# Reordered side-job schedule for the attention phase: earlier normalised-input and K jobs in the first pair, and a later output-weight transpose in the steady and last pairs

A Trainium2 kernel in raw Bass, reviewed for correctness before it was run.

## The reference

~~~python
import numpy as np
import jax
import jax.numpy as jnp
def _softmax(x, axis=-1):
    return jax.nn.softmax(x, axis=axis)
def _gelu(x):
    return jax.nn.gelu(x, approximate=True)
def _silu(x):
    return jax.nn.silu(x)
def _sigmoid(x):
    return jax.nn.sigmoid(x)
def _layernorm(x, axis=-1, eps=1e-05):
    m = jnp.mean(x, axis=axis, keepdims=True)
    v = jnp.var(x, axis=axis, keepdims=True)
    return (x - m) / jnp.sqrt(v + eps)
def _scatter_add(tgt, idx, src, axis=0):
    return tgt.at[idx].add(src)
def _segment_sum(src, seg, n):
    return jax.ops.segment_sum(src, seg, n)
kernel_name = 'mk_macaron_d1_jaxref_r8_7b8f40'
def setup_inputs(seed: int=0):
    np.random.seed(seed)
    _w = jnp.asarray
    def _L0_attn_setup():
        import jax, jax.numpy as jnp
        import numpy as np
        B, N, D = (2, 256, 128)
        H, DH = (16, 64)
        SOFTCLAMP = 50.0
        SCALE = DH ** (-0.5)
        key = jax.random.key(seed)
        ks = jax.random.split(key, 5)
        std = D ** (-0.5)
        return {'x': jax.random.normal(ks[0], (B, N, D), dtype=jnp.float32), 'Wq': jax.random.normal(ks[1], (H * DH, D), dtype=jnp.float32) * std, 'Wk': jax.random.normal(ks[2], (H * DH, D), dtype=jnp.float32) * std, 'Wv': jax.random.normal(ks[3], (H * DH, D), dtype=jnp.float32) * std, 'Wo': jax.random.normal(ks[4], (D, H * DH), dtype=jnp.float32) * std}
    _L0_attn_in = _L0_attn_setup()
    def _L0_ffn_setup():
        import jax, jax.numpy as jnp
        import numpy as np
        EPS = 1e-08
        def _ternary_linear(x, w):
            alpha = jnp.mean(jnp.abs(w))
            w_t = jnp.sign(w) * (jnp.abs(w) > 0.5 * alpha).astype(w.dtype)
            w_q = w + jax.lax.stop_gradient(w_t - w)
            d = x.shape[-1]
            rms = jnp.sqrt(jnp.sum(x * x, axis=-1, keepdims=True)) / jnp.sqrt(jnp.asarray(d, x.dtype))
            x_norm = x / (rms + EPS)
            return jnp.einsum('bsd,fd->bsf', x_norm, w_q)
        key = jax.random.key(seed)
        k1, k2, k3 = jax.random.split(key, 3)
        d_model, d_ff = (128, 512)
        B, S = (4, 512)
        x = jax.random.normal(k1, (B, S, d_model), dtype=jnp.float32)
        w_up = jax.random.normal(k2, (d_ff, d_model), dtype=jnp.float32) * 0.02
        w_down = jax.random.normal(k3, (d_model, d_ff), dtype=jnp.float32) * 0.02
        return {'x': x, 'w_up': w_up, 'w_down': w_down}
    _L0_ffn_in = _L0_ffn_setup()
    _d = {'L0_attn_x': _L0_attn_in['x'], 'L0_attn_Wq': _L0_attn_in['Wq'], 'L0_attn_Wk': _L0_attn_in['Wk'], 'L0_attn_Wv': _L0_attn_in['Wv'], 'L0_attn_Wo': _L0_attn_in['Wo'], 'L0_ffn_w_up': _L0_ffn_in['w_up'], 'L0_ffn_w_down': _L0_ffn_in['w_down']}
    _x0 = _d['L0_attn_x']
    _d['L0_attn_x'] = jax.random.normal(jax.random.fold_in(jax.random.key(seed), 1), (1, 2048, 128), dtype=_x0.dtype)
    del _x0
    return _d
def reference(L0_attn_x, L0_attn_Wq, L0_attn_Wk, L0_attn_Wv, L0_attn_Wo, L0_ffn_w_up, L0_ffn_w_down):
    def _L0_attn_ref(x, Wq, Wk, Wv, Wo):
        import jax, jax.numpy as jnp
        import numpy as np
        B, N, D = (2, 256, 128)
        H, DH = (16, 64)
        SOFTCLAMP = 50.0
        SCALE = DH ** (-0.5)
        b, n, _ = x.shape
        q = jnp.einsum('bnd,fd->bnf', x, Wq).reshape(b, n, H, DH).transpose(0, 2, 1, 3)
        k = jnp.einsum('bnd,fd->bnf', x, Wk).reshape(b, n, H, DH).transpose(0, 2, 1, 3)
        v = jnp.einsum('bnd,fd->bnf', x, Wv).reshape(b, n, H, DH).transpose(0, 2, 1, 3)
        sim = jnp.einsum('bhid,bhjd->bhij', q, k) * SCALE
        sim = SOFTCLAMP * jnp.tanh(sim / SOFTCLAMP)
        causal = jnp.tril(jnp.ones((n, n), dtype=bool))
        sim = jnp.where(causal, sim, jnp.finfo(sim.dtype).min)
        attn = jax.nn.softmax(sim, axis=-1)
        out = jnp.einsum('bhij,bhjd->bhid', attn, v)
        out = out.transpose(0, 2, 1, 3).reshape(b, n, H * DH)
        return jnp.einsum('bnf,df->bnd', out, Wo)
    def _L0_ffn_ref(x, w_up, w_down):
        import jax, jax.numpy as jnp
        import numpy as np
        EPS = 1e-08
        def _ternary_linear(x, w):
            alpha = jnp.mean(jnp.abs(w))
            w_t = jnp.sign(w) * (jnp.abs(w) > 0.5 * alpha).astype(w.dtype)
            w_q = w + jax.lax.stop_gradient(w_t - w)
            d = x.shape[-1]
            rms = jnp.sqrt(jnp.sum(x * x, axis=-1, keepdims=True)) / jnp.sqrt(jnp.asarray(d, x.dtype))
            x_norm = x / (rms + EPS)
            return jnp.einsum('bsd,fd->bsf', x_norm, w_q)
        h = jax.nn.gelu(_ternary_linear(x, w_up), approximate=False)
        return _ternary_linear(h, w_down)
    x = L0_attn_x
    x = x + 0.5 * _L0_ffn_ref(_layernorm(x, axis=-1), L0_ffn_w_up, L0_ffn_w_down)
    x = x + _L0_attn_ref(_layernorm(x, axis=-1), L0_attn_Wq, L0_attn_Wk, L0_attn_Wv, L0_attn_Wo)
    x = x + 0.5 * _L0_ffn_ref(_layernorm(x, axis=-1), L0_ffn_w_up, L0_ffn_w_down)
    return x
_drawn_inputs = setup_inputs
def setup_inputs(seed=0):
    import zlib
    import numpy as np
    out = dict(_drawn_inputs(seed))
    spreads = {}
    factors = {}
    for name, (base, spread) in spreads.items():
        noise = np.random.default_rng([zlib.crc32(name.encode()), seed]).standard_normal(out[name].shape)
        drawn = base * np.exp(spread * noise) if base else spread * noise
        out[name] = jnp.asarray(drawn.astype(out[name].dtype))
    for name, factor in factors.items():
        out[name] = (out[name] * factor).astype(out[name].dtype)
    return out
~~~

## The kernel before

This version passed the check below.

~~~python
from contextlib import ExitStack
import concourse.bass as bass
from concourse import mybir
ALU = mybir.AluOpType
ACT = mybir.ActivationFunctionType
F32 = mybir.dt.float32
F32R = mybir.dt.float32r
P = 128
CH = 512
TPC = CH // P
LEAD = 4
AHEAD = 2
PBUF = 5
ROT = 14
def causal_units(chunks):
    units = []
    for c in reversed(range(chunks)):
        units += [(c, TPC * c + k, P * k) for k in range(TPC)]
        units += [(c, jt, 0) for jt in reversed(range(TPC * c))]
    return units
def bass_macaron_block(nc: bass.Bass, x, wq, wk, wv, wo, w_up, w_down, out):
    _, N, D = x.shape
    F = w_up.shape[0]
    HDH = wq.shape[0]
    DH = 64
    PAIRS = HDH // P
    TILES = N // P
    CHUNKS = N // CH
    FT = F // P
    LN_EPS, RMS_EPS = 1e-5, 1e-8
    SOFTCLAMP = 50.0
    SCALE = DH ** -0.5
    assert D == P and N % CH == 0 and HDH % P == 0 and P == 2 * DH and F % P == 0 and CHUNKS == 4
    UNITS_OF = causal_units(CHUNKS)
    UNITS = len(UNITS_OF)
    first_unit = {c: min(u for u, x_ in enumerate(UNITS_OF) if x_[0] == c) for c in range(CHUNKS)}
    last_unit = {c: max(u for u, x_ in enumerate(UNITS_OF) if x_[0] == c) for c in range(CHUNKS)}
    rank = {c: CHUNKS - 1 - c for c in range(CHUNKS)}
    diag_rank = {}
    for u, (c, jt, _) in enumerate(UNITS_OF):
        if jt >= TPC * c:
            diag_rank[u] = len(diag_rank) + 1
    DIAGS = len(diag_rank)
    POOL_SUMS = (7, 9, 12, 14, 20, 22, 24, 26, 32, 34)
    JOBS = [
        (14, "WT", 0, 1), (15, "WoT", 0, 0), (16, "K", 3, 1), (18, "den", 3, 0), (19, "V", 3, 1), (21, "out", 3, 0),
        (22, "Q", 3, 1), (24, "K", 2, 1), (26, "V", 2, 1), (30, "den", 2, 0), (31, "K", 1, 1), (33, "out", 2, 0),
        (34, "V", 1, 1), (35, "Q", 2, 1), (37, "Q", 1, 1), (38, "den", 1, 0), (40, "K", 0, 1), (42, "den", 0, 0),
        (43, "out", 1, 0), (45, "V", 0, 1), (46, "out", 0, 0), (50, "Q", 0, 1),
    ]
    FIRST_JOBS = [(-1, "xa", 3, 0), (-1, "WT", 0, 0), (-1, "xa", 2, 0), (-1, "K", 3, 0), (-1, "Q", 3, 0),
                  (-1, "V", 3, 0), (-1, "K", 2, 0), (1, "xa", 1, 0), (2, "V", 2, 0), (3, "K", 1, 0), (4, "xa", 0, 0),
                  (6, "V", 1, 0), (7, "K", 0, 0), (9, "Q", 2, 0), (10, "V", 0, 0), (12, "Q", 1, 0), (13, "Q", 0, 0)]
    LAST_JOBS = [(15, "WoT", 0, 0), (18, "den", 3, 0), (21, "out", 3, 0), (24, "fin", 3, 0), (30, "den", 2, 0),
                 (33, "out", 2, 0), (36, "fin", 2, 0), (38, "den", 1, 0), (UNITS, "out", 1, 0), (UNITS, "den", 0, 0),
                 (UNITS, "fin", 1, 0), (UNITS, "out", 0, 0), (UNITS, "fin", 0, 0)]
    ORDER = list(reversed(range(CHUNKS)))
    CHAIN = {"K": 1, "Q": 1, "WT": 1, "den": 3}
    NJ, NFJ = len(JOBS), len(FIRST_JOBS)
    NC = sum(CHAIN.get(j[1], 0) for j in JOBS)
    NFC = sum(CHAIN.get(j[1], 0) for j in FIRST_JOBS)
    assert NJ % 2 == 0 and len(JOBS) == len(LAST_JOBS) + 9 and JOBS == sorted(JOBS, key=lambda j: j[0])
    with ExitStack() as ctx:
        def sb(name, shape, dt=F32):
            return ctx.enter_context(nc.sbuf_tensor(name, shape, dt))
        def sem(name):
            return ctx.enter_context(nc.semaphore(name))
        psum = ctx.enter_context(nc.psum_tensor("psum", [P, 8, CH], F32))
        ident = sb("ident", [P, P])
        ones = sb("ones", [P, P])
        causal = sb("causal", [P, 2, P])
        X = sb("X", [P, TILES, D])
        w_up_nat = sb("w_up_nat", [P, FT, D])
        w_dn_nat = sb("w_dn_nat", [P, F])
        tern_neg = sb("tern_neg", [P, F])
        w_up_t = sb("w_up_t", [P, F], F32R)
        w_dn_t = sb("w_dn_t", [P, FT, D], F32R)
        abs_sum = sb("abs_sum", [P, 2])
        thr = sb("thr", [P, 4])
        stats = sb("stats", [P, TILES, 6])
        mv = sb("mv", [P, TILES, 2])
        root_in = sb("root_in", [P, 2, TILES])
        root_out = sb("root_out", [P, 2, TILES])
        small = sb("small", [P, TILES])
        scale_t = sb("scale_t", [P, TILES])
        shift_t = sb("shift_t", [P, TILES])
        xn = sb("xn", [P, 4, TPC, D])
        xaT = sb("xaT", [P, N])
        yT = sb("yT", [P, N])
        Qs = sb("Qs", [P, 2, N], F32R)
        K1 = sb("K1", [P, 2, N], F32R)
        K2 = sb("K2", [P, 2, N], F32R)
        V = sb("V", [P, TILES, P])
        clamped = sb("clamped", [P, 2, 2, CH])
        probs = sb("probs", [P, PBUF, 2, CH])
        psums = sb("psums", [P, 2, 2, CH])
        den_t = sb("den_t", [P, CH])
        den_r = sb("den_r", [P, CH // 32])
        den_b = sb("den_b", [P, CH])
        rden = sb("rden", [P, CH])
        OT = sb("OT", [P, 2, CH])
        raw_qkv = sb("raw_qkv", [P, 3, D])
        raw_o = sb("raw_o", [P, P])
        WTh = sb("WTh", [P, 2, P], F32R)
        WTl = sb("WTl", [P, 2, P], F32R)
        WvT = sb("WvT", [P, P])
        xah = sb("xah", [P, N], F32R)
        xal = sb("xal", [P, N], F32R)
        WoT = sb("WoT", [P, D])
        xh = K1[:, 0, 0:2 * CH].rearrange("p (b n) -> p b n", b=2)
        xl = K1[:, 1, 0:2 * CH].rearrange("p (b n) -> p b n", b=2)
        hh, hl = ([T[:, part, :].rearrange("p (f n) -> p f n", f=FT) for T in (Qs, K2)] for part in range(2))
        h = probs[:, 0:4, :, :].rearrange("p a b n -> p (a b) n").rearrange("p (b f) n -> p b f n", b=2)
        hsq = [clamped[:, :, :, :].rearrange("p a b n -> p (a b) n"), psums[:, :, :, :].rearrange("p a b n -> p (a b) n")]
        consts_ready = sem("consts_ready")
        x_loaded = [sem(f"x_loaded{c}") for c in range(CHUNKS)]
        ffn_w_loaded = sem("ffn_w_loaded")
        vstep = sem("vstep")
        gstep = sem("gstep")
        abs_summed = sem("abs_summed")
        thr_summed = sem("thr_summed")
        tern_ready = sem("tern_ready")
        tern_turned = sem("tern_turned")
        tern_stored = sem("tern_stored")
        root_asked = sem("root_asked")
        root_done = sem("root_done")
        xn_ready = sem("xn_ready")
        xn_turned = sem("xn_turned")
        xh_ready = sem("xh_ready")
        xl_ready = sem("xl_ready")
        up_done = sem("up_done")
        gelu_done = sem("gelu_done")
        sq_done = sem("sq_done")
        h_split = sem("h_split")
        down_done = sem("down_done")
        ss_done = sem("ss_done")
        yT_stored = sem("yT_stored")
        y_turned = sem("y_turned")
        x_updated = sem("x_updated")
        yT_cleared = sem("yT_cleared")
        scale_ready = sem("scale_ready")
        xa_ready = sem("xa_ready")
        xah_stored = sem("xah_stored")
        xaT_stored = sem("xaT_stored")
        raw_loaded = sem("raw_loaded")
        raw_o_loaded = sem("raw_o_loaded")
        side_done = sem("side_done")
        side_taken = sem("side_taken")
        vchain = sem("vchain")
        k_swapped = sem("k_swapped")
        scored = sem("scored")
        clamp_done = sem("clamp_done")
        exp_done = sem("exp_done")
        masked = sem("masked")
        summed = sem("summed")
        pv_done = sem("pv_done")
        normed = sem("normed")
        out_stored = sem("out_stored")
        x_v = x[0].rearrange("(t p) d -> p t d", p=P)
        out_v = out[0].rearrange("(t p) d -> p t d", p=P)
        wqkv_rows = [w.rearrange("(a p) d -> a p d", p=P) for w in (wq, wk, wv)]
        wo_cols = wo.rearrange("d (a f) -> a d f", f=P)
        def S(slot):
            return psum[:, 2 * slot:2 * slot + 2, :]
        def O(q):
            return psum[:, 4 + q % 2, :]
        def side(i, first=False):
            return psum[:, 6 + (i if first else i + NFJ) % 2, :]
        Y_BANK, SS_BANK = psum[:, 6, :], psum[:, 7, :]
        block = ctx.enter_context(nc.Block())
        @block.sync
        def _(sp):
            for c in range(CHUNKS):
                sp.dma_start(X[:, TPC * c:TPC * (c + 1), :], x_v[:, TPC * c:TPC * (c + 1), :]).then_inc(x_loaded[c], 16)
            def load_qkv(pair):
                for i, w in enumerate(wqkv_rows):
                    sp.dma_start(raw_qkv[:, i, :], w[pair]).then_inc(raw_loaded, 16)
            def swap_k(pair, c, taken):
                sp.wait_ge(side_taken, taken)
                sp.wait_ge(k_swapped, (pair * CHUNKS + rank[c]) * 32)
                cols = slice(CH * c, CH * (c + 1))
                sp.dma_start(K2[DH:P, :, cols].bitcast(F32), K1[0:DH, :, cols].bitcast(F32)).then_inc(k_swapped, 16)
                sp.dma_start(K2[0:DH, :, cols].bitcast(F32), K1[DH:P, :, cols].bitcast(F32)).then_inc(k_swapped, 16)
            load_qkv(0)
            sp.dma_start(raw_o[:, :], wo_cols[0]).then_inc(raw_o_loaded, 16)
            for i, (_, kind, c, _) in enumerate(FIRST_JOBS):
                if kind == "K":
                    swap_k(0, c, i + 1)
            with sp.Fori(0, PAIRS - 1) as p:
                load_qkv(p + 1)
                for i, (_, kind, c, nxt) in enumerate(JOBS):
                    if kind == "K":
                        swap_k(p + 1, c, p * NJ + NFJ + i + 1)
                    if kind == "WoT":
                        sp.wait_ge(side_taken, p * NJ + NFJ + i + 1)
                        sp.dma_start(raw_o[:, :], wo_cols[p + 1]).then_inc(raw_o_loaded, 16)
            for r, c in enumerate(ORDER):
                sp.wait_ge(x_updated, CHUNKS + 1 + r)
                sp.dma_start(out_v[:, TPC * c:TPC * (c + 1), :], X[:, TPC * c:TPC * (c + 1), :]).then_inc(out_stored, 16)
            sp.wait_ge(out_stored, 16 * CHUNKS)
        @block.tensor
        def _(pe):
            pe.wait_ge(consts_ready, 3)
            pe.wait_ge(abs_summed, 4)
            pe.matmul(SS_BANK[:, 0:2], ones[:, :], abs_sum[:, :], start=True, stop=True).then_inc(thr_summed, 1)
            pe.wait_ge(tern_ready, 2)
            for f in range(FT):
                pe.transpose(psum[:, 0, P * f:P * (f + 1)], w_up_nat[:, f, :], ident[:, :])
            for f in range(FT):
                last = pe.transpose(psum[:, 1, P * f:P * (f + 1)], w_dn_nat[:, P * f:P * (f + 1)], ident[:, :])
            last.then_inc(tern_turned, 1)
            pe.wait_ge(tern_stored, 2)
            def turn_xn(n, free):
                pe.wait_ge(xn_ready, n + 1)
                if free is not None:
                    pe.wait_ge(*free)
                for t in range(TPC):
                    last = pe.transpose(psum[:, n % 2, P * t:P * (t + 1)], xn[:, n % 2, t, :], ident[:, :])
                last.then_inc(xn_turned, 1)
            def ffn(k):
                b = CHUNKS * k
                def turn(c):
                    n = b + c
                    turn_xn(n, (xl_ready, b + c - 1) if c >= 2 else None)
                turn(0)
                for c in range(CHUNKS):
                    if c + 1 < CHUNKS:
                        turn(c + 1)
                    pe.wait_ge(xl_ready, b + c + 1)
                    pe.wait_ge(xh_ready, b + c + 1)
                    for f in range(FT):
                        if c > 0:
                            pe.wait_ge(gelu_done, FT * (b + c - 1) + f + 1)
                        bank = psum[:, 2 + f, :]
                        w = w_up_t[:, P * f:P * (f + 1)]
                        pe.matmul(bank, w, xh[:, c % 2, :], start=True, stop=False)
                        pe.matmul(bank, w, xl[:, c % 2, :], start=False, stop=True).then_inc(up_done, 1)
                    if c > 0:
                        down(b, c - 1)
                    if c > 1:
                        sum_h(b, c - 2)
                down(b, CHUNKS - 1)
                sum_h(b, CHUNKS - 2)
                sum_h(b, CHUNKS - 1)
                for r in range(CHUNKS):
                    turn_y(b, r)
            def down(b, c):
                if c > 0:
                    pe.wait_ge(yT_stored, b + c)
                for f in range(FT):
                    pe.wait_ge(h_split, FT * (b + c) + f + 1)
                    w = w_dn_t[:, f, :]
                    pe.matmul(Y_BANK, w, hh[c % 2][:, f, :], start=(f == 0), stop=False)
                    last = pe.matmul(Y_BANK, w, hl[c % 2][:, f, :], start=False, stop=(f == FT - 1))
                last.then_inc(down_done, 1)
            def sum_h(b, c):
                pe.wait_ge(gstep, 3 * (b + c + 1))
                for t in range(TPC):
                    i = TPC * c + t
                    last = pe.matmul(SS_BANK[:, i:i + 1], hsq[c % 2][:, 0, P * t:P * (t + 1)], ones[:, 0:1],
                                     start=True, stop=True)
                last.then_inc(ss_done, 1)
            def turn_y(b, r):
                c = ORDER[r]
                pe.wait_ge(yT_stored, b + c + 1)
                if r >= 2:
                    pe.wait_ge(x_updated, b + r - 1)
                turn_tokens(psum[:, r % 2, :], c).then_inc(y_turned, 1)
            def turn_tokens(bank, c):
                for t in range(TPC):
                    last = pe.transpose(bank[:, P * t:P * (t + 1)],
                                        yT[:, CH * c + P * t:CH * c + P * (t + 1)], ident[:, :])
                return last
            ffn(0)
            def job(i_in, base, entry, pair, first=False):
                _, kind, c, _ = entry
                bank = side(i_in, first)
                cols = slice(CH * c, CH * (c + 1))
                if not first:
                    pe.wait_ge(side_taken, base + i_in - 1)
                elif i_in > 1:
                    pe.wait_ge(side_taken, i_in - 1)
                if kind in "KQ":
                    w = slice("QK".index(kind), "QK".index(kind) + 1)
                    pe.matmul(bank, WTh[:, w, :], xah[:, cols], start=True, stop=False)
                    pe.matmul(bank, WTh[:, w, :], xal[:, cols], start=False, stop=False)
                    last = pe.matmul(bank, WTl[:, w, :], xah[:, cols], start=False, stop=True)
                elif kind == "V":
                    for t in range(TPC):
                        a = CH * c + P * t
                        last = pe.matmul(bank[:, P * t:P * (t + 1)], xaT[:, a:a + P], WvT[:, :],
                                         start=True, stop=True)
                elif kind == "WT":
                    pe.wait_ge(raw_loaded, (pair + 1) * 48)
                    for i in range(3):
                        last = pe.transpose(bank[:, P * i:P * (i + 1)], raw_qkv[:, i, :], ident[:, :])
                elif kind == "WoT":
                    pe.wait_ge(raw_o_loaded, (pair + 1) * 16)
                    last = pe.transpose(bank[:, 0:P], raw_o[:, :], ident[:, :])
                elif kind == "xa":
                    pe.wait_ge(xa_ready, rank[c] + 1)
                    for t in range(TPC):
                        last = pe.transpose(bank[:, P * t:P * (t + 1)], xn[:, rank[c], t, :], ident[:, :])
                elif kind == "fin":
                    out_i = next(i for i, e in enumerate(LAST_JOBS) if e[1:3] == ("out", c))
                    pe.wait_ge(side_taken, base + out_i + 1)
                    last = turn_tokens(bank, c)
                elif kind == "den":
                    pe.wait_ge(summed, pair * UNITS + last_unit[c] + 1)
                    for a in range(2):
                        last = pe.matmul(bank[DH * a:DH * (a + 1), :], ones[:, 0:DH], psums[:, rank[c] % 2, a, :],
                                         start=True, stop=True)
                elif kind == "out":
                    pe.wait_ge(normed, pair * CHUNKS + rank[c] + 1)
                    last = pe.matmul(bank, WoT[:, :], OT[:, rank[c] % 2, :], start=True, stop=True)
                last.then_inc(side_done, 1)
            def first_use(jt, c):
                return jt % TPC == (0 if jt >= TPC * c else TPC - 1)
            def score(pair, u, need=None, fresh=False):
                c, jt, off = UNITS_OF[u]
                slot = u % 2
                if not (fresh and u < 2):
                    pe.wait_ge(clamp_done, pair * UNITS + u - 1)
                if need is not None:
                    pe.wait_ge(side_taken, need)
                if c == CHUNKS - 1 and first_use(jt, c):
                    pe.wait_ge(k_swapped, (pair * CHUNKS + rank[jt // TPC] + 1) * 32)
                for a in range(2):
                    o = S(slot)[:, a, off:CH]
                    q = Qs[:, a, CH * c + off:CH * (c + 1)]
                    pe.matmul(o, K1[:, a, P * jt:P * (jt + 1)], q, start=True, stop=False)
                    last = pe.matmul(o, K2[:, a, P * jt:P * (jt + 1)], q, start=False, stop=True)
                last.then_inc(scored, 1)
            def attend(pair, u, need=None, fresh=False):
                c, jt, off = UNITS_OF[u]
                first, last_one = u == first_unit[c], u == last_unit[c]
                if u in diag_rank:
                    pe.wait_ge(masked, pair * DIAGS + diag_rank[u])
                else:
                    pe.wait_ge(exp_done, pair * UNITS + u + 1)
                if first and not fresh and rank[c] != 1:
                    pe.wait_ge(normed, pair * CHUNKS + rank[c] - 1)
                if need is not None:
                    pe.wait_ge(side_taken, need)
                for a in range(2):
                    o = O(rank[c])[DH * a:DH * (a + 1), off:CH]
                    last = pe.matmul(o, V[:, jt, DH * a:DH * (a + 1)], probs[:, u % PBUF, a, off:CH],
                                     start=first, stop=last_one)
                last.then_inc(pv_done, 1)
            def two_slots(pair, s, jobs, base):
                now = [(i, e) for i, e in enumerate(jobs) if e[0] in (s, s + 1)]
                for i, e in now:
                    if e[1] == "den":
                        job(i, base, e, pair)
                for u in (s + LEAD, s + LEAD + 1):
                    if u < UNITS:
                        score(pair, u)
                    elif jobs is not LAST_JOBS:
                        score(pair + 1, u - UNITS)
                for i, e in now:
                    if e[1] != "den":
                        job(i, base, e, pair + 1 if e[3] else pair)
                for v in (s, s + 1):
                    attend(pair + v // UNITS, v % UNITS)
            def first_two_slots(s):
                for u in (s + LEAD, s + LEAD + 1):
                    score(0, u, score_needs(u), True)
                for i, e in enumerate(FIRST_JOBS):
                    if e[0] in (s, s + 1):
                        job(i, 0, e, 0, first=True)
                for v in (s, s + 1):
                    attend(0, v, after("V", UNITS_OF[v][1] // TPC), True)
            def after(kind, c):
                return 1 + next(i for i, e in enumerate(FIRST_JOBS) if e[1:3] == (kind, c))
            def score_needs(u):
                c, jt, _ = UNITS_OF[u]
                return max(after("K", jt // TPC), after("Q", c))
            for i, e in enumerate(FIRST_JOBS):
                if e[0] < 0:
                    job(i, 0, e, 0, first=True)
            for u in range(LEAD):
                score(0, u, score_needs(u), fresh=True)
            for s in range(0, ROT, 2):
                first_two_slots(s)
            with pe.Fori(0, PAIRS - 1) as p:
                for s in range(ROT, ROT + UNITS, 2):
                    two_slots(p, s, JOBS, p * NJ + NFJ)
            for s in range(ROT, UNITS, 2):
                two_slots(PAIRS - 1, s, LAST_JOBS, (PAIRS - 1) * NJ + NFJ)
            for i, e in enumerate(LAST_JOBS):
                if e[0] >= UNITS:
                    job(i, (PAIRS - 1) * NJ + NFJ, e, PAIRS - 1)
            ffn(1)
        @block.scalar
        def _(act):
            def roots(n):
                act.wait_ge(root_asked, n + 1)
                act.activation(root_out[:, :, :], root_in[:, :, :], ACT.Sqrt).then_inc(root_done, 1)
            def high_part(b, c):
                act.wait_ge(xn_turned, b + c + 1)
                if c >= 2:
                    act.wait_ge(up_done, FT * (b + c - 1))
                act.copy(xh[:, c % 2, :], psum[:, c % 2, :]).then_inc(xh_ready, 1)
            def ffn(k):
                b = CHUNKS * k
                high_part(b, 0)
                for c in range(CHUNKS):
                    if c + 1 < CHUNKS:
                        high_part(b, c + 1)
                    for f in range(FT):
                        act.wait_ge(up_done, FT * (b + c) + f + 1)
                        if c >= 2:
                            act.wait_ge(h_split, FT * (b + c - 2) + f + 1)
                            act.wait_ge(sq_done, FT * (b + c - 2) + f + 1)
                        act.activation(h[:, c % 2, f, :], psum[:, 2 + f, :], ACT.Gelu).then_inc(gelu_done, 1)
                    if c > 0:
                        store_y(b, c - 1)
                    for f in range(FT):
                        act.wait_ge(gelu_done, FT * (b + c) + f + 1)
                        if c >= 2 and f == 0:
                            act.wait_ge(ss_done, b + c - 1)
                        o = hsq[c % 2][:, f, :]
                        act.activation(o, h[:, c % 2, f, :], ACT.Square).then_inc(sq_done, 1)
                store_y(b, CHUNKS - 1)
            def store_y(b, c):
                act.wait_ge(down_done, b + c + 1)
                act.copy(yT[:, CH * c:CH * (c + 1)], Y_BANK).then_inc(yT_stored, 1)
            act.dma_start(w_up_nat[:, :, :], w_up.rearrange("(t p) d -> p t d", p=P)).then_inc(ffn_w_loaded, 16)
            act.dma_start(w_dn_nat[:, :], w_down).then_inc(ffn_w_loaded, 16)
            roots(0)
            ffn(0)
            roots(1)
            roots(2)
            def normalise_xa(r):
                act.wait_ge(scale_ready, 1)
                for t in range(TPC):
                    i = TPC * ORDER[r] + t
                    ins = act.activation(xn[:, r, t, :], X[:, i, :], ACT.Identity, bias=shift_t[:, i:i + 1],
                                         scale=scale_t[:, i:i + 1])
                ins.then_inc(xa_ready, 1)
            def store_xa(r):
                i = next(i for i, e in enumerate(FIRST_JOBS) if e[1:3] == ("xa", ORDER[r]))
                cols = slice(CH * ORDER[r], CH * (ORDER[r] + 1))
                act.wait_ge(side_done, i + 1)
                act.copy(xah[:, cols], side(i, True)).then_inc(xah_stored, 1)
                act.copy(xaT[:, cols], side(i, True)).then_inc(xaT_stored, 1)
            normalise_xa(0)
            normalise_xa(1)
            store_xa(0)
            normalise_xa(2)
            store_xa(1)
            def clamp(pair, u, fresh=False):
                c, jt, off = UNITS_OF[u]
                act.wait_ge(scored, pair * UNITS + u + 1)
                if not (fresh and u < 2):
                    act.wait_ge(exp_done, pair * UNITS + u - 1)
                act.activation(clamped[:, u % 2, :, off:CH], S(u % 2)[:, :, off:CH], ACT.Tanh,
                               scale=SCALE / SOFTCLAMP).then_inc(clamp_done, 1)
            def exps(pair, u, fresh=False):
                c, jt, off = UNITS_OF[u]
                act.wait_ge(clamp_done, pair * UNITS + u + 1)
                if not (fresh and u < PBUF):
                    act.wait_ge(pv_done, pair * UNITS + u + 1 - PBUF)
                    act.wait_ge(summed, pair * UNITS + u + 1 - PBUF)
                act.activation(probs[:, u % PBUF, :, off:CH], clamped[:, u % 2, :, off:CH], ACT.Exp,
                               scale=SOFTCLAMP).then_inc(exp_done, 1)
            def slot(pair, s, fresh=False, last=False):
                if s + 1 < UNITS:
                    clamp(pair, s + 1, fresh)
                elif not last:
                    clamp(pair + 1, s + 1 - UNITS)
                exps(pair + s // UNITS, s % UNITS, fresh)
            clamp(0, 0, True)
            for s in range(ROT):
                slot(0, s, True)
                if s == 0:
                    normalise_xa(3)
                elif s == 2:
                    store_xa(2)
                elif s == 6:
                    store_xa(3)
            with act.Fori(0, PAIRS - 1) as p:
                for s in range(ROT, ROT + UNITS):
                    slot(p, s)
            for s in range(ROT, UNITS):
                slot(PAIRS - 1, s, last=True)
            roots(3)
            ffn(1)
            roots(4)
        @block.gpsimd
        def _(pool):
            pool.memset(ones[:, :], 1.0).then_inc(consts_ready, 1)
            pool.memset(ident[:, :], 0.0).then_inc(consts_ready, 1)
            pool.wait_ge(consts_ready, 2)
            pool.affine_select(out=ident[:, :], in_=ident[:, :], pattern=[[-1, P]], compare_op=ALU.not_equal,
                               fill=1.0, base=0, channel_multiplier=1).then_inc(consts_ready, 1)
            pool.memset(causal[:, :, :], 1.0).then_inc(consts_ready, 1)
            pool.wait_ge(consts_ready, 4)
            pool.affine_select(out=causal[:, :, :], in_=causal[:, :, :], pattern=[[0, 2], [1, P]],
                               compare_op=ALU.is_ge, fill=0.0, base=0, channel_multiplier=-1).then_inc(consts_ready, 1)
            pool.wait_ge(consts_ready, 5)
            def sum_squares(k):
                for c in range(CHUNKS):
                    n = CHUNKS * k + c
                    sq = hsq[c % 2]
                    pool.wait_ge(sq_done, FT * (n + 1))
                    pool.tensor_tensor(sq[:, 0, :], sq[:, 0, :], sq[:, 1, :], ALU.add).then_inc(gstep, 1)
                    pool.tensor_tensor(sq[:, 2, :], sq[:, 2, :], sq[:, 3, :], ALU.add).then_inc(gstep, 1)
                    pool.wait_ge(gstep, 3 * n + 2)
                    pool.tensor_tensor(sq[:, 0, :], sq[:, 0, :], sq[:, 2, :], ALU.add).then_inc(gstep, 1)
            def mask(pair, u):
                c, jt, off = UNITS_OF[u]
                pool.wait_ge(exp_done, pair * UNITS + u + 1)
                tile = probs[:, u % PBUF, :, off:off + P]
                pool.tensor_tensor(tile, tile, causal[:, :, :], ALU.mult).then_inc(masked, 1)
            def add_probs(pair, u):
                c = UNITS_OF[u][0]
                pool.wait_ge(exp_done, pair * UNITS + u + 1)
                pool.wait_ge(summed, pair * UNITS + u)
                total = psums[:, rank[c] % 2, :, :]
                pool.tensor_tensor(total, total, probs[:, u % PBUF, :, :], ALU.add).then_inc(summed, 1)
            sum_squares(0)
            def slot(pair, u):
                if u in diag_rank:
                    mask(pair, u)
                if u in POOL_SUMS:
                    add_probs(pair, u)
            for s in range(ROT):
                slot(0, s)
            with pool.Fori(0, PAIRS - 1) as p:
                for s in range(ROT, ROT + UNITS):
                    slot(p + s // UNITS, s % UNITS)
            for s in range(ROT, UNITS):
                slot(PAIRS - 1, s)
            sum_squares(1)
        @block.vector
        def _(dve):
            steps = [0]
            def step(ins):
                steps[0] += 1
                ins.then_inc(vstep, 1)
                dve.wait_ge(vstep, steps[0])
            def ternary():
                dve.wait_ge(ffn_w_loaded, 32)
                w_up_flat = w_up_nat[:, :, :].rearrange("p t d -> p (t d)")
                for i, w in enumerate((w_up_flat, w_dn_nat[:, :])):
                    dve.scalar_tensor_tensor(tern_neg[:, :], w, -1.0, w, ALU.mult, ALU.max).then_inc(abs_summed, 1)
                    dve.wait_ge(abs_summed, 2 * i + 1)
                    dve.tensor_reduce(abs_sum[:, i:i + 1], tern_neg[:, :], mybir.AxisListType.X,
                                      ALU.add).then_inc(abs_summed, 1)
                    dve.wait_ge(abs_summed, 2 * i + 2)
                dve.wait_ge(thr_summed, 1)
                dve.tensor_scalar(thr[:, 0:2], SS_BANK[:, 0:2], 0.5 / (F * D), None, ALU.mult)
                step(dve.tensor_scalar(thr[:, 2:4], SS_BANK[:, 0:2], -0.5 / (F * D), None, ALU.mult))
                for i, w in enumerate((w_up_flat, w_dn_nat[:, :])):
                    step(dve.tensor_scalar(tern_neg[:, :], w, thr[:, 2 + i:3 + i], None, ALU.is_lt))
                    dve.scalar_tensor_tensor(w, w, thr[:, i:i + 1], tern_neg[:, :], ALU.is_gt,
                                             ALU.subtract).then_inc(tern_ready, 1)
                    dve.wait_ge(tern_ready, i + 1)
                dve.wait_ge(tern_turned, 1)
                dve.tensor_copy(w_up_t[:, :], psum[:, 0, :]).then_inc(tern_stored, 1)
                dve.tensor_copy(w_dn_t[:, :, :].rearrange("p t d -> p (t d)"), psum[:, 1, :]).then_inc(tern_stored, 1)
                dve.memset(yT[:, :], 0.0).then_inc(yT_cleared, 1)
            def statistics(c):
                for t in range(TPC * c, TPC * (c + 1)):
                    ins = dve.bn_stats(stats[:, t, :], X[:, t, :])
                step(ins)
                for t in range(TPC * c, TPC * (c + 1)):
                    ins = dve.bn_aggr(mv[:, t, :], stats[:, t, :])
                step(ins)
            def norm_scale(n, with_rms):
                step(dve.tensor_scalar(root_in[:, 0, :], mv[:, :, 1], LN_EPS, None, ALU.add))
                if with_rms:
                    step(dve.reciprocal(small[:, :], root_in[:, 0, :]))
                    ins = dve.tensor_tensor(root_in[:, 1, :], small[:, :], mv[:, :, 1], ALU.mult)
                else:
                    ins = dve.tensor_copy(root_in[:, 1, :], root_in[:, 0, :])
                ins.then_inc(root_asked, 1)
                if n == 0:
                    ternary()
                dve.wait_ge(root_done, n + 1)
                if with_rms:
                    step(dve.scalar_tensor_tensor(small[:, :], root_out[:, 1, :], RMS_EPS, root_out[:, 0, :],
                                                  ALU.add, ALU.mult))
                    step(dve.reciprocal(scale_t[:, :], small[:, :]))
                else:
                    step(dve.reciprocal(scale_t[:, :], root_out[:, 0, :]))
            def normalise(n, c):
                if n >= 2:
                    dve.wait_ge(xn_turned, n - 1)
                for t in range(TPC):
                    i = TPC * c + t
                    ins = dve.tensor_scalar(xn[:, n % 2, t, :], X[:, i, :], mv[:, i, 0:1], scale_t[:, i:i + 1],
                                            ALU.subtract, ALU.mult)
                ins.then_inc(xn_ready, 1)
            def low_part(b, c):
                dve.wait_ge(xh_ready, b + c + 1)
                if c >= 2:
                    dve.wait_ge(up_done, FT * (b + c - 1))
                dve.tensor_tensor(xl[:, c % 2, :], psum[:, c % 2, :], xh[:, c % 2, :].bitcast(F32),
                                  ALU.subtract).then_inc(xl_ready, 1)
            def ffn(k, n_root):
                b = CHUNKS * k
                normalise(b, 0)
                normalise(b + 1, 1)
                low_part(b, 0)
                for c in range(CHUNKS):
                    if c + 1 < CHUNKS:
                        low_part(b, c + 1)
                    if c + 2 < CHUNKS:
                        normalise(b + c + 2, c + 2)
                    if c > 0:
                        dve.wait_ge(down_done, b + c)
                    for f in range(FT):
                        dve.wait_ge(gelu_done, FT * (b + c) + f + 1)
                        step(dve.tensor_copy(hh[c % 2][:, f, :], h[:, c % 2, f, :]))
                        dve.tensor_tensor(hl[c % 2][:, f, :], h[:, c % 2, f, :], hh[c % 2][:, f, :].bitcast(F32),
                                          ALU.subtract).then_inc(h_split, 1)
                dve.wait_ge(ss_done, b + CHUNKS)
                dve.tensor_scalar(root_in[:, 0, :], SS_BANK[:, 0:TILES], 1.0 / F, None,
                                  ALU.mult).then_inc(root_asked, 1)
                dve.wait_ge(root_done, n_root + 1)
                step(dve.tensor_scalar(small[:, :], root_out[:, 0, :], RMS_EPS, 2.0, ALU.add, ALU.mult))
                step(dve.reciprocal(scale_t[:, :], small[:, :]))
                for r, c in enumerate(ORDER):
                    dve.wait_ge(y_turned, b + r + 1)
                    for t in range(TPC):
                        i = TPC * c + t
                        ins = dve.scalar_tensor_tensor(X[:, i, :], psum[:, r % 2, P * t:P * (t + 1)],
                                                       scale_t[:, i:i + 1], X[:, i, :], ALU.mult, ALU.add)
                    ins.then_inc(x_updated, 1)
                    if k == 0:
                        dve.wait_ge(x_updated, r + 1)
                        statistics(c)
            for c in range(CHUNKS):
                dve.wait_ge(x_loaded[c], 16)
                statistics(c)
            norm_scale(0, True)
            ffn(0, 1)
            norm_scale(2, False)
            dve.wait_ge(vstep, steps[0])
            dve.scalar_tensor_tensor(shift_t[:, :], mv[:, :, 0], -1.0, scale_t[:, :], ALU.mult,
                                     ALU.mult).then_inc(scale_ready, 1)
            dve.memset(yT[:, :], 0.0).then_inc(yT_cleared, 1)
            def split(bank, c, T, chain):
                cols = slice(CH * c, CH * (c + 1))
                lo, hi = slice(0, DH), slice(DH, P)
                dve.tensor_copy(T[lo, 0, cols], bank[lo, :])
                dve.tensor_copy(T[hi, 1, cols], bank[hi, :]).then_inc(vchain, 1)
                dve.wait_ge(vchain, chain + 1)
                dve.tensor_tensor(T[hi, 0, cols], bank[lo, :], T[lo, 0, cols].bitcast(F32), ALU.subtract)
                return dve.tensor_tensor(T[lo, 1, cols], bank[hi, :], T[hi, 1, cols].bitcast(F32), ALU.subtract)
            def last_use(pair, units):
                return (pair - 1) * UNITS + units
            def take(i, base, entry, pair, chain, first=False):
                _, kind, c, _ = entry
                bank = side(i, first)
                cols = slice(CH * c, CH * (c + 1))
                dve.wait_ge(side_done, base + i + 1)
                if kind == "K":
                    if not first:
                        dve.wait_ge(scored, last_use(pair, first_unit[c] + TPC))
                    split(bank, c, K1, chain).then_inc(side_taken, 1)
                elif kind == "Q":
                    if not first:
                        dve.wait_ge(scored, last_use(pair, last_unit[c] + 1))
                    split(bank, c, Qs, chain).then_inc(side_taken, 1)
                elif kind == "V":
                    if not first:
                        dve.wait_ge(pv_done, last_use(pair, first_unit[c] + TPC))
                    dve.tensor_copy(V[:, TPC * c:TPC * (c + 1), :].rearrange("p t f -> p (t f)"),
                                    bank).then_inc(side_taken, 1)
                elif kind == "WT":
                    qk = bank[:, 0:2 * P].rearrange("p (i f) -> p i f", i=2)
                    dve.tensor_copy(WTh[:, :, :], qk).then_inc(vchain, 1)
                    dve.tensor_copy(WvT[:, :], bank[:, 2 * P:3 * P])
                    dve.wait_ge(vchain, chain + 1)
                    dve.tensor_tensor(WTl[:, :, :], qk, WTh[:, :, :].bitcast(F32), ALU.subtract).then_inc(side_taken, 1)
                elif kind == "xa":
                    dve.wait_ge(xah_stored, rank[c] + 1)
                    dve.wait_ge(xaT_stored, rank[c] + 1)
                    dve.tensor_tensor(xal[:, cols], bank, xah[:, cols].bitcast(F32), ALU.subtract).then_inc(side_taken, 1)
                elif kind == "fin":
                    x_c = X[:, TPC * c:TPC * (c + 1), :].rearrange("p t d -> p (t d)")
                    dve.tensor_tensor(x_c, bank, x_c, ALU.add).then_inc(side_taken, 1)
                    dve.wait_ge(side_taken, base + i + 1)
                    statistics(c)
                elif kind == "WoT":
                    dve.tensor_copy(WoT[:, :], bank[:, 0:P]).then_inc(side_taken, 1)
                elif kind == "den":
                    dve.transpose(den_t[:, :], bank).then_inc(side_taken, 1)
                    dve.wait_ge(side_taken, base + i + 1)
                    own = den_t[:, :].rearrange("p (b k) -> p b k", k=32)
                    dve.reciprocal(den_r[:, :], own[:, :, 0]).then_inc(vchain, 1)
                    dve.wait_ge(vchain, chain + 1)
                    dve.tensor_copy(den_b[:, :].rearrange("p (b k) -> p b k", k=32),
                                    den_r[:, :].unsqueeze(2).broadcast_to([P, CH // 32, 32])).then_inc(vchain, 1)
                    dve.wait_ge(vchain, chain + 2)
                    dve.transpose(rden[:, :], den_b[:, :]).then_inc(vchain, 1)
                    dve.wait_ge(vchain, chain + 3)
                    dve.wait_ge(pv_done, pair * UNITS + last_unit[c] + 1)
                    dve.tensor_tensor(OT[:, rank[c] % 2, :], O(rank[c]), rden[:, :], ALU.mult).then_inc(normed, 1)
                elif kind == "out":
                    dve.tensor_tensor(yT[:, cols], bank, yT[:, cols], ALU.add).then_inc(side_taken, 1)
            def add_probs(pair, u):
                c, jt, off = UNITS_OF[u]
                if u in POOL_SUMS:
                    return
                if u in diag_rank:
                    dve.wait_ge(masked, pair * DIAGS + diag_rank[u])
                else:
                    dve.wait_ge(exp_done, pair * UNITS + u + 1)
                dve.wait_ge(summed, pair * UNITS + u)
                total = psums[:, rank[c] % 2, :, off:CH]
                new = probs[:, u % PBUF, :, off:CH]
                if u == first_unit[c]:
                    dve.tensor_copy(total, new).then_inc(summed, 1)
                else:
                    dve.tensor_tensor(total, total, new, ALU.add).then_inc(summed, 1)
            def chain_before(jobs, i):
                return sum(CHAIN.get(e[1], 0) for e in jobs[:i])
            def slot(pair, s, jobs, base, chain):
                for i, e in enumerate(jobs):
                    if e[0] == s:
                        take(i, base, e, pair + 1 if e[3] else pair, chain + chain_before(jobs, i))
                u = s + AHEAD
                if u < UNITS:
                    add_probs(pair, u)
                elif jobs is not LAST_JOBS:
                    add_probs(pair + 1, u - UNITS)
            for s in range(-1, ROT):
                for i, e in enumerate(FIRST_JOBS):
                    if e[0] == s:
                        take(i, 0, e, 0, chain_before(FIRST_JOBS, i), first=True)
                if s == -1:
                    for u in range(AHEAD):
                        add_probs(0, u)
                else:
                    add_probs(0, s + AHEAD)
            with dve.Fori(0, PAIRS - 1) as p:
                for s in range(ROT, ROT + UNITS):
                    slot(p, s, JOBS, p * NJ + NFJ, p * NC + NFC)
            for s in range(ROT, UNITS + ROT):
                slot(PAIRS - 1, s, LAST_JOBS, (PAIRS - 1) * NJ + NFJ, (PAIRS - 1) * NC + NFC)
            norm_scale(3, True)
            ffn(1, 4)
_INS = ["L0_attn_x", "L0_attn_Wq", "L0_attn_Wk", "L0_attn_Wv", "L0_attn_Wo", "L0_ffn_w_up", "L0_ffn_w_down"]
def kernel(**inputs):
    import numpy as _np
    import concourse.bacc as _bacc
    from concourse import mybir as _mybir
    from concourse.bass_utils import run_bass_kernel_spmd as _run
    nc = _bacc.Bacc("TRN2", target_bir_lowering=False, num_devices=1)
    arrays, args = {}, []
    for name in _INS:
        a = _np.ascontiguousarray(inputs[name])
        arrays[f"in_{name}_dram"] = a
        args.append(nc.dram_tensor(f"in_{name}_dram", a.shape, _mybir.dt.from_np(a.dtype), kind="ExternalInput").ap())
    shape = tuple(inputs["L0_attn_x"].shape)
    args.append(nc.dram_tensor("out_0_dram", shape, _mybir.dt.float32, kind="ExternalOutput").ap())
    bass_macaron_block(nc, *args)
    r = _run(nc, [arrays], core_ids=[0])
    return r.results[0]["out_0_dram"]
~~~

## The change

The attention phase interleaves small side jobs (projections, weight transposes, denominators, output products) with the score/attend stream, through two alternating PSUM banks. The change brings the last two normalised-input chunks and the K projections forward in the first pair, so scores against older key chunks find their operands ready. ScalarE normalises chunk 0 and stores chunk 1 before its first clamp instead of between softmax slots. In the steady and last pairs the Wo transpose moves to slot 17, so the next pair's first K projection directly follows the weight transpose.

~~~diff
--- before.py
+++ after.py
@@ -42,17 +42,17 @@
             diag_rank[u] = len(diag_rank) + 1
     DIAGS = len(diag_rank)
     POOL_SUMS = (7, 9, 12, 14, 20, 22, 24, 26, 32, 34)
     JOBS = [
-        (14, "WT", 0, 1), (15, "WoT", 0, 0), (16, "K", 3, 1), (18, "den", 3, 0), (19, "V", 3, 1), (21, "out", 3, 0),
+        (14, "WT", 0, 1), (16, "K", 3, 1), (17, "WoT", 0, 0), (18, "den", 3, 0), (19, "V", 3, 1), (21, "out", 3, 0),
         (22, "Q", 3, 1), (24, "K", 2, 1), (26, "V", 2, 1), (30, "den", 2, 0), (31, "K", 1, 1), (33, "out", 2, 0),
         (34, "V", 1, 1), (35, "Q", 2, 1), (37, "Q", 1, 1), (38, "den", 1, 0), (40, "K", 0, 1), (42, "den", 0, 0),
         (43, "out", 1, 0), (45, "V", 0, 1), (46, "out", 0, 0), (50, "Q", 0, 1),
     ]
     FIRST_JOBS = [(-1, "xa", 3, 0), (-1, "WT", 0, 0), (-1, "xa", 2, 0), (-1, "K", 3, 0), (-1, "Q", 3, 0),
-                  (-1, "V", 3, 0), (-1, "K", 2, 0), (1, "xa", 1, 0), (2, "V", 2, 0), (3, "K", 1, 0), (4, "xa", 0, 0),
-                  (6, "V", 1, 0), (7, "K", 0, 0), (9, "Q", 2, 0), (10, "V", 0, 0), (12, "Q", 1, 0), (13, "Q", 0, 0)]
-    LAST_JOBS = [(15, "WoT", 0, 0), (18, "den", 3, 0), (21, "out", 3, 0), (24, "fin", 3, 0), (30, "den", 2, 0),
+                  (-1, "K", 2, 0), (-1, "xa", 1, 0), (-1, "V", 3, 0), (-1, "K", 1, 0), (0, "xa", 0, 0),
+                  (2, "V", 2, 0), (3, "K", 0, 0), (6, "V", 1, 0), (9, "Q", 2, 0), (10, "V", 0, 0), (12, "Q", 1, 0), (13, "Q", 0, 0)]
+    LAST_JOBS = [(17, "WoT", 0, 0), (18, "den", 3, 0), (21, "out", 3, 0), (24, "fin", 3, 0), (30, "den", 2, 0),
                  (33, "out", 2, 0), (36, "fin", 2, 0), (38, "den", 1, 0), (UNITS, "out", 1, 0), (UNITS, "den", 0, 0),
                  (UNITS, "fin", 1, 0), (UNITS, "out", 0, 0), (UNITS, "fin", 0, 0)]
     ORDER = list(reversed(range(CHUNKS)))
     CHAIN = {"K": 1, "Q": 1, "WT": 1, "den": 3}
@@ -448,8 +448,10 @@
             normalise_xa(1)
             store_xa(0)
             normalise_xa(2)
             store_xa(1)
+            normalise_xa(3)
+            store_xa(2)
             def clamp(pair, u, fresh=False):
                 c, jt, off = UNITS_OF[u]
                 act.wait_ge(scored, pair * UNITS + u + 1)
                 if not (fresh and u < 2):
@@ -472,13 +474,9 @@
                 exps(pair + s // UNITS, s % UNITS, fresh)
             clamp(0, 0, True)
             for s in range(ROT):
                 slot(0, s, True)
-                if s == 0:
-                    normalise_xa(3)
-                elif s == 2:
-                    store_xa(2)
-                elif s == 6:
+                if s == 2:
                     store_xa(3)
             with act.Fori(0, PAIRS - 1) as p:
                 for s in range(ROT, ROT + UNITS):
                     slot(p, s)
~~~

## The check

The check is the build for the chip, then a run in the instruction-level simulator with its race detector on. The run must end, and the outputs must be finite and agree with the reference within bounds. The ways it can end:

A. it passes
B. a data race: two accesses to the same memory (SBUF, PSUM or DRAM) that nothing orders, a PSUM bank conflict among them
C. a semaphore race: a wait that different increments can meet, or an increment or clear that is not ordered with a wait and can change what the wait sees
D. deadlock or hang: instructions wait on each other for ever, whether the build finds the cycle, the simulator stops, or the run times out
E. NaN or inf turns up in an output or on the way
F. wrong values: finite, but they differ from the reference by more than the check allows
G. a read of memory that was never written or still holds another tile's data, or an access out of bounds
H. the build refuses the kernel: no space, an operand or instruction that the hardware rules do not allow, or a check of the builder such as low-precision accumulation
I. the chip stops the program with an error

## The review, before the run

Sizes: UNITS = 40, PAIRS = 8, NFJ = 17, NJ = 22 and LAST_JOBS has 13 entries, so the asserts hold (22 is even, 22 = 13 + 9, JOBS is sorted by slot).

**Side-bank protocol.** Job i uses bank 6 or 7 by parity. PE waits for `side_taken` at `base + i_in - 1`, so jobs up to i-2 are taken. This frees the bank. It also covers operands that the take of a job at least two places earlier writes before it increments `side_taken`, but not those made by the job directly before.

**FIRST_JOBS, new order:** xa3(0), WT(1), xa2(2), K3(3), Q3(4), K2(5), xa1(6), V3(7), K1(8), xa0(9), V2(10), K0(11), V1(12), Q2(13), V0(14), Q1(15), Q0(16).
- K3 waits for 2, which covers xa3 and WT.
- K2 waits for 4, which covers xa2.
- K1 waits for 7, which just covers xa1.
- K0 waits for 10, which just covers xa0.
- `score_needs` and `after` are computed from the list, so the score and attend waits follow the new order.

**ScalarE order.** `store_xa(2)` before the first clamp waits for `side_done` >= 7. PE reaches that using `xa_ready` >= 3 and `side_taken` >= 5, with no score in between. `store_xa(3)` after slot 2 waits for `side_done` >= 10. PE first issues scores 4 and 5, which need `clamp_done` 3 and 4, and `clamp(0, 3)` is in slot 2. DVE waits in its slot 0 for that store, and ScalarE needs no `summed` before exps(5). There is no cycle.

**Buffers.** `normalise_xa(3)` writes `xn[:, 3]`, which nothing else uses, and X is final at `scale_ready`. DVE reads an xa bank only after `xah_stored` and `xaT_stored`, so the two engines do not meet in one PSUM bank.

**SP and chains.** K swaps keep the order 3, 2, 1, 0, so the `k_swapped` counts hold. The `raw_o` reload still follows WoT's take. `vchain` offsets come from list order, which matches DVE's order.

**JOBS, new order:** WT(0), K3(1), WoT(2), den3(3), V3(4), out3(5), and so on.
- WoT is safe: out3 waits for base+4, and the previous pair's out0 was read long before.
- V3 waits for base+3, so WvT is covered.
- K3 is the doubtful place. It multiplies by `WTh[:, w, :]` and `WTl[:, w, :]`, which DVE writes in `take` for WT, ending with side count base+1. K3 is now index 1, so PE waits only for base + 1 - 1 = base. That count is reached by the previous pair's Q0. Before the change K3 was index 2 and waited for base+1.

**Can another chain order WT's take before K3?** After issuing WT, PE waits for `exp_done` 15 and 16 in attend 14 and 15, and for `clamp_done` 19 and 20 in scores 20 and 21. `clamp_done` 20 puts ScalarE past exps(17), which needs `pv_done` >= 13 and `summed` >= 13.

The thirteenth sum is GpSimd's unit 12. It depends on DVE's unit 11, issued in DVE slot 9. WT's take is in DVE slot 14, before unit 16's sum, so `summed` would have to reach 17 to imply it. Attend 14 and 15 need neither `masked` nor `normed`, and scores 20 and 21 need no `k_swapped`. WoT does wait for base+1, but PE issues it after K3.

So the DVE writes of WTh and WTl and the PE reads are unordered in every steady trip. In simulated time DVE probably finishes first, because ScalarE still has two slots to run, so the numbers may be right. A detector that follows required increments would still report the pair. If PE did win, K would be projected with the previous pair's weights: finite but wrong.

Dtypes, shapes and numerics are untouched.

Least trust: `(14, "WT", 0, 1), (16, "K", 3, 1)` as neighbours under `pe.wait_ge(side_taken, base + i_in - 1)`.

A 0.11, B 0.81, C 0.02, D 0.02, E 0.005, F 0.02, G 0.005, H 0.005, I 0.005.

Forecast: B.

## The result

The version failed with a data race.

~~~text
RaceCondition: Single-core race (core 0)
READ(WTh) without proper synchronization with prior op WRITE(WTh) which is DVE instruction #214, but this READ is only synchronized with DVE instructions through #212.
Prior Instruction I-3161 : DVE TensorCopy wait:S[side_done]>=R[DVE_tmp_3158] out=[dt.float32r@WTh_set:[[256, 128], [1, 256]]] in=[dt.float32@psum_set+3584:[[4096, 128], [1, 256]]]  update:S[vchain]++1
Current Instruction I-639 :  PE Matmult wait:S[side_taken]>=R[PE_tmp_636] out=[dt.float32@psum_set+3072:[[4096, 128], [1, 512]]] in=[dt.float32r@xah_set+1536:[[2048, 128], [1, 512]], dt.float32r@WTh_set+128:[[256, 128], [1, 128]]] start_tensor_calc=True stop_tensor_calc=False tile_size=(128, 128) tile_position=(0, 0) 
~~~

## The repair

A later version passed the same check. Against the failing version:

~~~diff
--- before.py
+++ after.py
@@ -43,7 +43,7 @@
     DIAGS = len(diag_rank)
     POOL_SUMS = (7, 9, 12, 14, 20, 22, 24, 26, 32, 34)
     JOBS = [
-        (14, "WT", 0, 1), (16, "K", 3, 1), (17, "WoT", 0, 0), (18, "den", 3, 0), (19, "V", 3, 1), (21, "out", 3, 0),
+        (14, "WT", 0, 1), (16, "WoT", 0, 0), (17, "K", 3, 1), (18, "den", 3, 0), (19, "V", 3, 1), (21, "out", 3, 0),
         (22, "Q", 3, 1), (24, "K", 2, 1), (26, "V", 2, 1), (30, "den", 2, 0), (31, "K", 1, 1), (33, "out", 2, 0),
         (34, "V", 1, 1), (35, "Q", 2, 1), (37, "Q", 1, 1), (38, "den", 1, 0), (40, "K", 0, 1), (42, "den", 0, 0),
         (43, "out", 1, 0), (45, "V", 0, 1), (46, "out", 0, 0), (50, "Q", 0, 1),
@@ -51,7 +51,7 @@
     FIRST_JOBS = [(-1, "xa", 3, 0), (-1, "WT", 0, 0), (-1, "xa", 2, 0), (-1, "K", 3, 0), (-1, "Q", 3, 0),
                   (-1, "K", 2, 0), (-1, "xa", 1, 0), (-1, "V", 3, 0), (-1, "K", 1, 0), (0, "xa", 0, 0),
                   (2, "V", 2, 0), (3, "K", 0, 0), (6, "V", 1, 0), (9, "Q", 2, 0), (10, "V", 0, 0), (12, "Q", 1, 0), (13, "Q", 0, 0)]
-    LAST_JOBS = [(17, "WoT", 0, 0), (18, "den", 3, 0), (21, "out", 3, 0), (24, "fin", 3, 0), (30, "den", 2, 0),
+    LAST_JOBS = [(16, "WoT", 0, 0), (18, "den", 3, 0), (21, "out", 3, 0), (24, "fin", 3, 0), (30, "den", 2, 0),
                  (33, "out", 2, 0), (36, "fin", 2, 0), (38, "den", 1, 0), (UNITS, "out", 1, 0), (UNITS, "den", 0, 0),
                  (UNITS, "fin", 1, 0), (UNITS, "out", 0, 0), (UNITS, "fin", 0, 0)]
     ORDER = list(reversed(range(CHUNKS)))
~~~

## Which parts matter

Each of these was run through the same check:

- only the part of the repair at lines 46 to 46 (from `(14, "WT", 0, 1), (16, "K", 3, 1), (17, "WoT", 0, 0), (18, "den", 3, 0`) of the failing version: passed the check
- only the part of the repair at lines 54 to 54 (from `LAST_JOBS = [(17, "WoT", 0, 0), (18, "den", 3, 0), (21, "out", 3, 0), `) of the failing version: failed with a data race, as before

## Why

**The rule the list order must keep.** In `job`, PE waits with `pe.wait_ge(side_taken, base + i_in - 1)`. That count is met once every job up to list place `i_in - 2` has been taken by DVE. It says nothing about the job directly before. The wait frees the bank, because banks alternate by parity. It also orders operands that the take of a job at least two places earlier writes before it increments `side_taken`; `den` increments at its first transpose, so its `OT` is ordered by `normed` instead.

**What broke it.** `WT` has two halves. PE transposes the raw weights into a side bank, then DVE's `take` writes `WTh`, `WvT` and `WTl`, and the last of these writes increments `side_taken`. The K job reads `WTh` and `WTl`. In the old list `WoT` stood between them, so K was at index 2 and waited for base + 1, the count that `WT`'s take produces. The change put `(16, "K", 3, 1)` directly after `(14, "WT", 0, 1)`. K became index 1 and waits only for base + 0.

**The tool's numbers.** In trip p = 0, base is NFJ = 17. The seventeenth increment of `side_taken` is the last subtraction of Q0, the final FIRST_JOBS entry.

DVE instructions counted in program order, waits not counted:
- Everything before the first pair's jobs: 158.
- FIRST_JOBS: four xa at 1, WT at 3, four K and four Q at 4 each, four V at 1, together 43.
- DVE's probability sums for units 0 to 15, less the GpSimd units 7, 9, 12 and 14: 12.

The total is 213. The copy `dve.tensor_copy(WTh[:, :, :], qk)` is therefore #214, as reported. #213 is the sum for unit 15 in slot 13, and #212 is Q0's last subtraction. "only synchronized with DVE instructions through #212" is exactly what a wait for 17 gives.

The operands agree. The write reads psum+3584, bank 7, which is `side(0)`. The read writes psum+3072, bank 6, which is `side(1)`. It uses `xah` at 1536, chunk 3, and `WTh` at 128, the K half.

No other chain supplies the missing order. Before K3, scores 20 and 21 need `clamp_done` up to 20, which on DVE's side leads back only to `summed` >= 13. The sum for unit 16, the first after `WT`'s take, would be the seventeenth. The later wait of `WoT` for base + 1 comes after K3 in PE's stream.

**The repair.** On line 46 `WoT` returns to index 1 and K3 to index 2. K3 then waits for base + 1, and the only increment that reaches it is the one on the `WTl` subtraction, DVE's last write of that take. This is a real cure: PE cannot start K3 until the weights are written. Line 46 alone passed.

What matters on line 46 is the list order. PE handles slots 16 and 17 in one `two_slots` call and issues non-den jobs in list order, so `WoT` and K swapped places there.

Line 54 only moves `WoT` from slot 17 to 16 in LAST_JOBS. The order is unchanged there, and that list has neither a WT nor a K. Alone it failed with a data race, as before.

FIRST_JOBS is untouched by the repair and passes. It keeps `xa` 2 between WT and K3, and its other producers are also at least two places ahead of their consumers.

**Not settled.** The message names only `WTh`. By the code the third K3 matmul's read of `WTl` is equally unordered, but no run shows it reported. Nor does any run show whether the output was wrong.

## On a chip

It could do harm on a chip: nothing makes PE wait for DVE's take of `WT` before K3, so K3 of the next pair could be projected with the previous pair's weights or a mixture, giving finite wrong numbers. This rests on the code and on the Trainium skill's "Trainium Architecture — The Big Picture", which says that engines run independently and that unsynchronised access to the same memory is a real hazard. Whether the timing would ever let PE win is not shown.

## The review in hindsight

The review was right in letter, buffer and cause. The deciding step was to renumber the list and put the new index into the wait: "K3 is now index 1, so PE waits only for base + 1 - 1 = base." It had first stated what that wait covers, "but not those made by the job directly before", so K3 stood out when each producer and consumer pair was compared.

It then closed the other way out. It followed `clamp_done`, `exp_done`, `pv_done` and `summed` backwards and found that they imply only `summed` >= 13, where 17 would be needed. The tool's "through #212" agrees: not even the sum for unit 15, #213, was ordered before the read.

Its closures of the reordered FIRST_JOBS and the new ScalarE order held up: the repaired version keeps both, and passes. `WoT` at slot 17 of LAST_JOBS passed in the run of line 46 alone; its place after K3 in JOBS was undone by the repair, so no passing run tests it. The printed report has DVE's write of `WTh` as the prior access, which fits its remark that DVE probably finishes first in simulated time; for `WTl` the remark remains untested.

## What to carry to other kernels

When a schedule is a list and a wait is computed from the place in the list, reordering entries can change which producers the wait covers. Write down how many places back the wait reaches, then check for each consumer in the new order that its producer lies at least that far ahead and writes the operand before it signals, or that another wait orders the two. An entry that looks unrelated may be the spacer that orders its two neighbours. Before calling a gap harmless, follow the other waits of the consuming engine back and compare the count they imply with the count that is needed.
